# A change to a kernel

A Trainium2 kernel in Tile. Each change is traced through the code before it is run; then its result is given, and at the end why.

## The inputs

From the reference program:

~~~python
kernel_name = 'mk_gnn_resnorm_d2_gnn_r16_2f83c0'
~~~

The reference program's inputs, by name, type and shape:

~~~text
x: float32 [2500, 128]
src: int32 [82500]
dst: int32 [82500]
edge_attr_100: float32 [82500, 100]
edge_weight: float32 [82500]
L0_gnn_mlp_w1: float32 [6, 100, 128]
L0_gnn_mlp_b1: float32 [6, 128]
L0_gnn_mlp_w2: float32 [6, 128, 128]
L0_gnn_mlp_b2: float32 [6, 128]
L0_gnn_conv_w1: float32 [6, 128, 128]
L0_gnn_conv_w2: float32 [6, 128, 128]
L0_gnn_conv_b2: float32 [6, 128]
L0_gnn_lin_w: float32 [6, 128, 128]
L0_gnn_lin_b: float32 [6, 128]
L1_gnn_W1: float32 [3, 128, 128]
L1_gnn_b1: float32 [3, 128]
L1_gnn_W2: float32 [3, 128, 128]
L1_gnn_b2: float32 [3, 128]
L1_gnn_eps: float32 [3]
~~~

## The kernel

This version passes the check below. Parts that the changes do not touch are left out, as marked.

~~~python
import math
from contextlib import ExitStack
import numpy as np
import concourse.bass as bass
import concourse.tile as tile
from concourse import mybir
F32 = mybir.dt.float32
F16 = mybir.dt.float16
F8 = mybir.dt.float8e4
I32 = mybir.dt.int32
AF = mybir.ActivationFunctionType
OP = mybir.AluOpType
AX = mybir.AxisListType
PSUM = bass.MemoryType.PSUM
DRAM = bass.MemoryType.DRAM
N, E, D, G = 2500, 82500, 128, 100
L0, L1 = 6, 3
W = 125
NB = N // W
NE = 645
NTL = 68
NSP = 14
NW = NB + NSP
NG = 5
CAP = 128
R = 104
NS = NB * NW * 128
# ... lines 28 to 30 left out
EAS, W1S, W2S, XS, H1S = 2.0 ** 13, 2.0 ** 8, 64.0, 4.0, 16.0
# ... lines 32 to 42 left out
GROUPS = [g for d in range(0, NB, 2) for g in groups_of_pair(d)]
NP = len(GROUPS)
CHUNKS = [list(range(c, min(NP, c + 3))) for c in range(0, NP, 3)]
NC = len(CHUNKS)
TILES = [x for g in GROUPS for x in g]
# ... lines 48 to 53 stand in the diff
    return 512 * len(t_groups(c)) + 4 * W * len(CHUNKS[c])
def spill_ranges():
    mean = np.full((NB, NB), 72.3)
    var = np.full((NB, NB), 200.0)
    mean[np.arange(NB), np.arange(NB)], var[np.arange(NB), np.arange(NB)] = 197.0, 400.0
    total = NSP * 128
    lo, hi = np.zeros((NB, NB), int), np.zeros((NB, NB), int)
    for d in range(NB):
        for s in range(NB):
            if s < NB // 2:
                a, va, b, vb = mean[d, :s].sum(), var[d, :s].sum(), mean[d, :s + 1].sum(), var[d, :s + 1].sum()
            else:
                a, va = total - mean[d, s:].sum(), var[d, s:].sum()
                b, vb = total - mean[d, s + 1:].sum(), var[d, s + 1:].sum()
            lo[d, s] = max(0, math.floor((a - 3.5 * va ** 0.5) / 128))
            hi[d, s] = min(NSP, math.ceil((b + 3.5 * vb ** 0.5) / 128))
    return lo, hi
LO, HI = spill_ranges()
BLOCKS = {(d, m): [s for s in range(NB) if LO[d, s] <= m < HI[d, s]] for d in range(NB) for m in range(NSP)}
SPW = max(len(b) for b in BLOCKS.values()) * W + 3
def source_end(d, k):
    return W * (BLOCKS[d, k - NB][-1] + 1)
REST = 128
SEQ = [(p, b) for p in range(9) for b in range(5)] + [(REST, b) for b in range(5)]
SEQ += [(p, b) for p in range(9, 128) for b in range(5)]
def edges_of(x):
    p, b = x
# ... lines 81 to 90 stand in the diff
def tables():
    t = np.stack([LO, HI]).reshape(1, 2, NB * NB) * 128.0
    return np.broadcast_to(t, (128, 2, NB * NB)).astype(np.float32).reshape(128, 2 * NB * NB)
def spread():
    e = np.arange(128 * NE)
    return (e + (NW * 128 - E // NB) * np.minimum(e // (E // NB), NB - 1)).astype(np.float32).reshape(128, NE)
def tile_bases():
    t = [W * k if k < NB else W * BLOCKS[d, k - NB][0] for d, k in TILES]
    return np.broadcast_to(np.array(t, np.float32), (128, len(t))).copy()
def adjacency_steps():
    steps = {}
    for d in range(NB):
        for q in range(NG):
            need = [AT[d, 4 * q + 3]]
            need += [AT[d, NB + m] for m in range(NSP) if any(s // 4 == q for s in BLOCKS[d, m])]
            steps.setdefault(max(need) // 4, []).append((d, q))
# ... lines 107 to 112 stand in the diff
        for d, q in dq:
            used[d, q] = p + LAG
    spl = [x for x in TILES if x[1] >= NB]
    sp = tr = 0
    for i, (d, k) in enumerate(spl):
        last = max(used[d, s // 4] for s in BLOCKS[d, k - NB])
        sp = max(sp, sum(1 for x in spl[i:] if AT[x] // 4 <= last))
    bg = [p for p in range(NP) if not is_spill(p)]
    for i, p in enumerate(bg):
# ... lines 122 to 127 stand in the diff
        self.ctx, self.tc, self.nc, self.a, self.out = ctx, tc, tc.nc, a, out
        self.layers = L0
        self.dram = ctx.enter_context(tc.tile_pool(name="dram", bufs=1, space=DRAM))
        self.consts = ctx.enter_context(tc.tile_pool(name="consts", bufs=1))
    def ap(self, t, offset, dims):
        return bass.AP(tensor=t.tensor, offset=t.offset + offset, ap=[list(d) for d in dims])
    def const_tiles(self):
# ... lines 135 to 140 left out
        self.ident = c.tile([128, 128], F16, name="ident")
        nc.vector.tensor_scalar(self.ident, ij, 0.0, None, op0=OP.is_equal)
# ... lines 143 to 149 left out
        self.cols16 = c.tile([128, SPW], F16, name="cols16")
        nc.gpsimd.iota(self.cols16, pattern=[[1, SPW]], base=1, channel_multiplier=0,
                       allow_small_or_imprecise_dtypes=True)
        self.flags = c.tile([128, 32], F32, name="flags")
        nc.vector.memset(self.flags, 0.0)
        self.n_flags = 0
# ... lines 156 to 168 stand in the diff
        eng.dma_start(t[127:128, :E - 127 * NE], self.ap(x, 127 * NE, [[NE, 1], [1, E - 127 * NE]]))
    def load_rows(self, pool, x, dt, name):
        nc = self.nc
# ... lines 172 to 177 left out
    def cosine(self, ang, ln, hpi):
        nc, V = self.nc, self.nc.vector
        V.tensor_scalar(ang, ln, 0.0, CUTOFF, op0=OP.max, op1=OP.min)
        nc.scalar.activation(ang, ang, AF.Sin, bias=hpi, scale=-math.pi / CUTOFF)
        V.tensor_scalar(ang, ang, 1.0, 0.5, op0=OP.add, op1=OP.mult)
        V.scalar_tensor_tensor(ang, ln, CUTOFF, ang, op0=OP.is_le, op1=OP.mult)
        V.scalar_tensor_tensor(ang, ln, 0.0, ang, op0=OP.is_ge, op1=OP.mult)
    def prep(self):
        nc, tc, a, ctx = self.nc, self.tc, self.a, self.ctx
        V = nc.vector
        self.first = ExitStack()
        mp = self.first.enter_context(tc.tile_pool(name="slots", bufs=1, side="right"))
# ... lines 190 to 200 stand in the diff
        ln = pre.tile([128, NE], F32, name="ln")
        V.memset(dst_i[96:, n1:], N - 1)
        V.memset(src_i[96:, n1:], NB * W + W // 2)
# ... lines 204 to 207 left out
        tabs = pre.tile([128, 2, NB * NB], F32, name="tabs")
        nc.sync.dma_start(tabs.rearrange("p a d -> p (a d)"), a["tables"])
        even = pre.tile([128, NE], F32, name="even")
        nc.sync.dma_start(even, a["spread"])
        self.const_tiles()
        nc.gpsimd.memset(self.zero, 0.0)
        self.load_weights(pre)
        for k in range(4):
# ... lines 216 to 222 stand in the diff
            self.scatter_chunk()
    def _slots(self, pre, pp, src_i, dst_i, ln, tabs, even):
        nc, V, P = self.nc, self.nc.vector, self.nc.gpsimd
        nn = NB * NB
        def flat(name, dt=F32):
            return pre.tile([128, NE], dt, name=name)
        def wide(name):
            t = pp.tile([128, 2, 512], F32, name=name)
            return t, t.rearrange("p a b -> p (a b)")[:, :NE]
        parts = ((0, 512), (512, NE))
        ang, cut = flat("ang"), flat("cut")
        hpi = pre.tile([128, 1], F32, name="hpi")
        V.memset(hpi, math.pi / 2)
        P.tensor_scalar(ang, ln, 0.0, CUTOFF, op0=OP.max, op1=OP.min)
        nc.scalar.activation(ang, ang, AF.Sin, bias=hpi, scale=-math.pi / CUTOFF)
# ... lines 238 to 242 left out
        db, sb, rel, key, keep = flat("db"), flat("sb", F16), flat("rel", F16), flat("key", F16), flat("keep", F16)
        V.tensor_scalar(tmp, dst_i, -62.0, 1.0 / W, op0=OP.add, op1=OP.mult)
        V.tensor_scalar(db, tmp, MAGIC, MAGIC, op0=OP.add, op1=OP.subtract)
# ... lines 246 to 248 left out
        V.tensor_scalar(sb, tmp2, MAGIC, MAGIC, op0=OP.add, op1=OP.subtract)
        V.scalar_tensor_tensor(key, rel, 32.0, sb, op0=OP.mult, op1=OP.add)
        ind = pre.tile([128, NB, NE], F16, name="ind")
        tall = pre.tile([128, NB], F32, name="tall")
        tot = pre.tile([128, NB], F32, name="tot")
        for s in range(NB):
# ... lines 255 to 258 left out
            V.tensor_scalar(junk, key, float(s), None, op0=OP.is_equal, op1=OP.add, accum_out=tot[:, s:s + 1])
        eno, dist = flat("eno"), flat("dist")
        P.iota(eno, pattern=[[1, NE]], base=0, channel_multiplier=NE, allow_small_or_imprecise_dtypes=True)
        V.scalar_tensor_tensor(dist, db, -float(E // NB), eno, op0=OP.mult, op1=OP.add)
        V.memset(keep[:, 0:1], 1.0)
        V.tensor_tensor(keep[:, 1:], rel[:, 1:], rel[:, :NE - 1], op=OP.is_equal)
        here = pre.tile([128, 3, NB], F32, name="here")
# ... lines 266 to 272 left out
        def dview(r):
            return here[:, r, :, None].to_broadcast([128, NB, NB])
        def cells(name):
            t = pre.tile([128, NB, NB], F32, name=name)
            return t, t.rearrange("p d s -> p (d s)")
        hp, hflat = cells("hp")
        h2, _ = cells("h2")
        V.tensor_tensor(h2, dview(0), tot[:, None, :].to_broadcast([128, NB, NB]), op=OP.mult)
        V.tensor_tensor(tot, tall, tot, op=OP.subtract)
        V.tensor_tensor(hp, dview(1), tot[:, None, :].to_broadcast([128, NB, NB]), op=OP.mult)
        V.tensor_tensor(hp, hp, h2, op=OP.add)
        cnt = pp.tile([128, 512], F32, name="cnt")
        pfx = pp.tile([128, 512], F32, name="pfx")
        nc.tensor.matmul(pfx[:, :nn], self.upper, hflat, start=True, stop=True)
        nc.tensor.matmul(cnt[:, :nn], self.onesf, hflat, start=True, stop=True)
        pview = pfx[:, :nn].rearrange("p (d s) -> p d s", d=NB)
        init = pre.tile([128, NB], F32, name="init")
# ... lines 290 to 296 stand in the diff
        nc.scalar.activation(junk, rel, AF.Square, bias=-0.5, accum_out=f_span)
        nc.scalar.activation(junk, dist, AF.Relu, bias=-float(E // NB + SLACK - 1), accum_out=f_dist)
        base, away = flat("base"), flat("away")
        nc.scalar.activation(away, db, AF.Copy, scale=float(NW * 128), bias=float(NB * 128 - CAP - 1))
        nc.scalar.activation(base, sb, AF.Copy, scale=128.0, bias=float(CAP - NB * 128))
# ... lines 302 to 307 left out
        gap = pre.tile([128, NB, 1], F32, name="gap")
        half = NB // 2
        lut = pre.tile([128, 2, NB], F32, name="lut")
        diag = pre.tile([128, 2, NB, 128], F16, name="diag")
        _, prank = wide("prank")
        _, pspill = wide("pspill")
        _, pdiff = wide("pdiff")
        full = float(NSP * 128)
        def spills():
            yield lambda: V.tensor_scalar(overf, cnt[:, :nn], float(-CAP), 0.0, op0=OP.add, op1=OP.max)
            yield lambda: V.tensor_tensor_scan(topf, resetf, overf, 0.0, op0=OP.mult, op1=OP.add)
            yield lambda: V.tensor_scalar(gap, top[:, :, NB - 1:], -1.0, full, op0=OP.mult, op1=OP.add)
            yield lambda: V.tensor_reduce(f_over, gap.rearrange("p d o -> p (d o)"), axis=AX.X, op=OP.min)
            yield lambda: V.tensor_tensor(top[:, :, half:], top[:, :, half:], gap.to_broadcast([128, NB, half]), op=OP.add)
            yield lambda: V.tensor_tensor(offf, topf, overf, op=OP.subtract)
            for r in range(2):
                yield lambda r=r: V.tensor_tensor(h2, off, dview(r), op=OP.mult)
                yield lambda r=r: V.tensor_reduce(lut[:, r], h2.rearrange("p d s -> p s d"), axis=AX.X, op=OP.add)
# ... lines 326 to 331 stand in the diff
        def marks():
            for s in range(NB):
                for r in range(2):
                    nc.scalar.activation(diag[:, r, s, :], self.ident, AF.Copy, scale=lut[:, r, s:s + 1])
        for f in spills():
            f()
        bad = pre.tile([128, 2], F32, name="bad")
        pos = flat("pos")
        place = [(r, s) for s in range(NB) for r in range(2)]
        for s in range(NB):
            scan = pre.tile([128, NE], F16, name="scan", bufs=4)
            own = pre.tile([128, NE], F16, name="own", bufs=4)
# ... lines 344 to 349 left out
            if s == 12:
                V.tensor_reduce(f_range, tabs[:, 0], axis=AX.X, op=OP.max)
                V.tensor_scalar(f_span, f_span, -0.25 * NE, None, op0=OP.add)
                V.tensor_scalar(f_order, f_order, -1.0, float(NE - 1), op0=OP.mult, op1=OP.add)
                V.tensor_reduce(bad[:, 0:1], self.flags[:, :self.n_flags], axis=AX.X, op=OP.max)
                pb = pp.tile([128, 512], F32, name="cnt")
                nc.tensor.matmul(pb[:, 0:1], self.onesf, bad[:, 0:1], start=True, stop=True)
            if s == 14:
                V.tensor_scalar(bad[:, 0:1], pb[:, 0:1], 0.0, None, op0=OP.is_gt)
                V.tensor_scalar(bad[:, 1:2], pb[:, 0:1], 0.0, None, op0=OP.is_le)
                nc.scalar.activation(even, even, AF.Copy, scale=bad[:, 0:1])
                nc.scalar.activation(base, base, AF.Copy, scale=bad[:, 1:2])
# ... lines 362 to 374 left out
            for lo, hi in parts:
                nc.tensor.matmul(prank[:, lo:hi], self.ident, own[:, lo:hi], start=(s == 0), stop=(s == NB - 1))
        self.to_columns(pp, ang, self.meta[:, :, 2], nc.scalar.copy)
        V.scalar_tensor_tensor(pos, prank, CAP + 1.0, base, op0=OP.is_lt, op1=OP.mult)
        V.scalar_tensor_tensor(tmp, prank, bad[:, 1:2], away, op0=OP.mult, op1=OP.add)
        V.tensor_tensor(pos, pos, tmp, op=OP.add)
        self.to_columns(pp, pos, self.posq, V.tensor_copy)
    def to_columns(self, pp, t, out, copy):
# ... lines 383 to 389 left out
        copy(out[:, 640:NE], t[:, 640:NE])
    def load_weights(self, p):
        nc, c, a = self.nc, self.consts, self.a
# ... lines 393 to 401 stand in the diff
        self.w2f = p.tile([128, L0, D], F32, name="w2f")
# ... lines 403 to 427 stand in the diff
                    nc.tensor.transpose(t[:, j * W:(j + 1) * W], self.xr[b][:, j, :], self.identf[:W, :W])
                V.tensor_copy(self.hT[:, 4 * b * W:4 * (b + 1) * W], t[:, :4 * W])
            tb = pp.tile([128, 2, L0], F32, name="tb")
            for k in range(2):
                nc.tensor.transpose(tb[:, k], bc[:, k], self.identf[:L0, :L0])
            V.tensor_copy(self.cb, tb)
            aw = p.tile([G + 1, L0, D], F32, name="aw")
# ... lines 435 to 437 left out
            V.tensor_scalar(co, co, float(G), EA_MAX - 1.0, op0=OP.is_lt, op1=OP.mult)
# ... lines 439 to 441 left out
            for b, lo, hi in ((0, 0, 512), (1, 512, L0 * D)):
                nc.tensor.matmul(sw[:, b, :hi - lo], co[:G + 1], awf[:, lo:hi], start=True, stop=True)
                V.tensor_reduce(self.flag(), sw[:, b, :hi - lo], axis=AX.X, op=OP.max)
                fl = self.flags[:, self.n_flags - 1:self.n_flags]
                V.tensor_scalar(fl, fl, PRE_MAX, None, op0=OP.is_ge)
# ... lines 447 to 453 stand in the diff
            V.scalar_tensor_tensor(b2f, b2f, W2S, hi, op0=OP.mult, op1=OP.subtract)
            h1 = p.tile([2, L0, D], F32, name="b2d")
            V.tensor_tensor(h1, hi, b2f, op=OP.subtract)
            V.scalar_tensor_tensor(self.b2[:2], h1, self.identf[:2, 0:1], b2f, op0=OP.mult, op1=OP.add)
    def bank(self, kind, shape=None, dt=F32):
        tags = self.banks[kind]
        n = self.turn.get(tags, 0)
        self.turn[tags] = n + 1
        return self.ps.tile(shape or [128, 512], dt, name=f"ps_{tags[n % len(tags)]}", tag=tags[n % len(tags)])
    def open_main(self):
        nc, tc, c, ctx, V = self.nc, self.tc, self.consts, self.ctx, self.nc.vector
        self.C = c.tile([128, 4 * NP], F32, name="C")
        self.idx = c.tile([128, NB * NSP], I32, name="idx")
        self.xtab = [self.dram.tile([N, D], F32, name=f"xtab{i}") for i in range(2)]
        self.eaD = self.dram.tile([NP, 104, 1024], F16, name="eaD")
        self.STD = self.dram.tile([NC, 128, max(st_len(c) for c in range(NC))], F8, name="STD")
        self.AD = self.dram.tile([NB, 128, NB * W], F16, name="AD")
# ... lines 471 to 474 left out
        self.st = self.edge.enter_context(tc.tile_pool(name="stream", bufs=2))
        self.wk = self.edge.enter_context(tc.tile_pool(name="work", bufs=2))
        self.p0 = self.first.enter_context(tc.tile_pool(name="first", bufs=2, side="right"))
        self.bases = self.p0.tile([128, 4 * NP], F32, name="bases", bufs=1)
# ... lines 479 to 481 left out
        self.banks = {"pre": ("b0",), "w": ("b2", "b3"), "g": ("b4",), "nd": ("b5",), "agg": ("b6",), "tp": ("b1", "b7")}
        self.groups = [(l, p) for l in range(self.layers) for p in range(NP)]
        self.info = {}
        self.xs = {}
        self.xready = set()
        self.later = {}
    def make_x(self, l, b):
        nc, V = self.nc, self.nc.vector
# ... lines 490 to 500 stand in the diff
        V.tensor_tensor(xl, x32f, xh, op=OP.subtract)
        self.xs[l, b] = (xh, xl)
        for lo, hi in ((0, 112), (112, W)):
            nc.sync.dma_start(self.ap(self.xtab[l % 2], (4 * b * W + lo) * D, [[D, hi - lo], [W * D, 4], [1, D]]), x32[lo:hi])
        self.xready.add((l, b))
    def load_edges(self, k):
        nc, er = self.nc, self.er[k % 4]
        if 5 * k >= len(SEQ):
            return
        p, _ = SEQ[5 * k]
        ea = self.a["ea"]
        if p == REST:
            nc.sync.dma_start(er[:127, :, :G], self.ap(ea, 640 * G, [[NE * G, 127], [G, 5], [1, G]]))
        elif p < 127:
            nc.sync.dma_start(er[:, :, :G], self.ap(ea, p * NE * G, [[G, 128], [128 * G, 5], [1, G]]))
        else:
            n = edges_of((p, 4))
            nc.sync.dma_start(er[:, :4, :G], self.ap(ea, p * NE * G, [[G, 128], [128 * G, 4], [1, G]]))
            nc.sync.dma_start(er[:n, 4, :G], self.ap(ea, (p * NE + 512) * G, [[G, n], [1, G]]))
    def scatter_chunk(self):
        nc, tc = self.nc, self.tc
        k, b = divmod(self.scattered, 5)
        x = SEQ[self.scattered]
        o = 5 * x[0]
        self.scattered += 1
        er, n = self.er[k % 4], edges_of(x)
# ... lines 527 to 536 stand in the diff
    def prep_load(self, c):
        nc = self.nc
        while self.scattered < bound(GROUPS[CHUNKS[c][-1]][-1][0]):
            self.scatter_chunk()
        rw = self.p0.tile([128, 12, R], F32, name="rw", bufs=2)
        for j, p in enumerate(CHUNKS[c]):
            g = GROUPS[p]
            for i, n in ((0, 4),) if g[0][0] == g[3][0] else ((0, 2), (2, 2)):
                s0 = g[i][0] * NW + g[i][1]
                ld = nc.sync.dma_start(rw[:, 4 * j + i:4 * j + i + n, :],
                                       self.ap(self.rows, s0 * 128 * R, [[R, 128], [128 * R, n], [1, R]]))
                self.tc.add_to_no_dep_group("rows", ld.ins)
        self.rw[c] = rw
    def prep_cols(self, c):
        nc, V = self.nc, self.nc.vector
        rw = self.rw[c]
        n = 4 * len(CHUNKS[c])
        o = 4 * CHUNKS[c][0]
        lo = self.p0.tile([128, 3, 12], F32, name="loc", bufs=3)
        V.scalar_tensor_tensor(lo[:, 0, :n], rw[:, :n, G + 1], EAS, self.bases[:, o:o + n], op0=OP.mult, op1=OP.subtract)
        nc.scalar.activation(self.C[:, o:o + n], rw[:, :n, G + 3], AF.Copy)
        a = 0
        while a < n:
# ... lines 560 to 563 left out
            V.tensor_scalar(lo[:, 1, a:b], rw[:, a:b, G + 2], EAS, float(-W * d), op0=OP.mult, op1=OP.add)
            a = b
        for j, p in enumerate(CHUNKS[c]):
# ... lines 567 to 570 left out
        self.loc[c] = lo
        self.ew[c] = self.st.tile([104, 3, 2, 512], F16, name="ew", bufs=3)
        self.ST[c] = self.st.tile([128, self.stw], F8, name="ST", bufs=6)
    def views(self, l, p):
        c = p // 3
        ST = self.ST[l * NC + c]
        tg = t_groups(c)
        s0 = 512 * len(tg) + 4 * W * (p % 3)
        S = ST[:, s0:s0 + 4 * W].rearrange("p (k n) -> p k n", k=4)
# ... lines 580 to 591 left out
        self.pt[p] = t
    def prep_halves(self, p):
        nc, V = self.nc, self.nc.vector
        c, j = divmod(p, 3)
        ew, t = self.ew[c], self.pt.pop(p)
        nc.scalar.activation(ew[:, j, 0, :], t[:104], AF.Copy, scale=EAS)
        V.scalar_tensor_tensor(ew[:, j, 1, :], t[:104], EAS, ew[:, j, 0, :], op0=OP.mult, op1=OP.subtract)
        n = len(CHUNKS[c])
        if j == n - 1:
            nc.sync.dma_start(self.ap(self.eaD, 3 * c * 104 * 1024, [[1024, 104], [104 * 1024, n], [1, 1024]]),
                              ew[:, :n].rearrange("p a b c -> p a (b c)"))
    def prep_marks(self, p):
        V = self.nc.vector
        c, j = divmod(p, 3)
        lo = self.loc[c]
        _, S = self.views(0, p)
        for i in range(4):
            V.tensor_scalar(S[:, i, :], self.cols16[:, :W], lo[:, 1, 4 * j + i:4 * j + i + 1], None,
                            op0=OP.is_equal, saturate=False)
        if not is_spill(p):
            self.tr[p] = self.p0.tile([128, 4, 128], F16, name="tr", bufs=RING_TR)
        for i, (d, k) in enumerate(GROUPS[p]):
            if k < NB:
                r, n = self.tr[p][:, i, :], 128
            else:
                self.sp[d, k] = self.p0.tile([128, SPW], F16, name="sp", bufs=RING_SP)
                n = W * len(BLOCKS[d, k - NB]) + 3
                r = self.sp[d, k][:, :n]
            V.tensor_scalar(r, self.cols16[:, :n], lo[:, 0, 4 * j + i:4 * j + i + 1], None, op0=OP.is_equal)
    def prep_turn(self, p):
        nc = self.nc
        c = p // 3
        if not is_spill(p):
            T, _ = self.views(0, p)
            t = self.bank("tp", [128, 4, 128], F16)
# ... lines 627 to 634 stand in the diff
    def adjacency(self, d, q):
        nc = self.nc
        p = self.bank("tp")
        for b in range(4):
            s = 4 * q + b
            o = AT[d, s]
            mm = [(self.tr[o // 4][:, b, :], o)]
            for m in range(LO[d, s], HI[d, s]):
                x = (s - BLOCKS[d, m][0]) * W
                mm.append((self.sp[d, NB + m][:, x:x + 128], AT[d, NB + m]))
            for i, (t, o) in enumerate(mm):
                nc.tensor.matmul(p[:, b * W:(b + 1) * W], t, self.views(0, o // 4)[1][:, o % 4, :],
                                 start=(i == 0), stop=(i == len(mm) - 1))
        st = self.p0.tile([128, 4 * W], F16, name="ast", bufs=2)
        nc.scalar.activation(st, p[:, :4 * W], AF.Copy)
        nc.sync.dma_start(self.ap(self.AD, d * 128 * NB * W + q * 4 * W, [[NB * W, 128], [1, 4 * W]]), st)
    def load_chunk(self, l, c):
        nc = self.nc
        n = len(CHUNKS[c])
        ew = self.st.tile([104, 3, 2, 512], F16, name="ew", bufs=3)
        nc.sync.dma_start(ew[:, :n].rearrange("p a b c -> p a (b c)"),
                          self.ap(self.eaD, 3 * c * 104 * 1024, [[1024, 104], [104 * 1024, n], [1, 1024]]))
        ST = self.st.tile([128, self.stw], F8, name="ST", bufs=6)
        nc.sync.dma_start(ST[:, :st_len(c)], self.STD[c][:, :st_len(c)])
        self.ew[l * NC + c], self.ST[l * NC + c] = ew, ST
    def end_of(self, p):
# ... lines 661 to 667 stand in the diff
        for i in range(4):
            m = self.spill_at[p] + i
            nc.gpsimd.indirect_dma_start(
                out=G4[:, i, :], out_offset=None, in_=self.xtab[l % 2][:self.end_of(p), :],
                in_offset=bass.IndirectOffsetOnAxis(ap=self.idx[:, m:m + 1], axis=0))
        self.info[t]["G"] = G4
    def sA(self, t):
        nc = self.nc
        l, g = self.groups[t]
        ew = self.ew[l * NC + g // 3]
        p = self.bank("pre")
        for i, (a, b) in enumerate(((0, 0), (0, 1), (1, 0))):
            nc.tensor.matmul(p, self.w1[:, a, l, :], ew[:G + 1, g % 3, b, :], start=(i == 0), stop=(i == 2))
        self.info[t]["pre"] = p
    def sB(self, t):
# ... lines 683 to 685 left out
        nc.scalar.activation(e, f["pre"], AF.Exp, scale=1.0 / (EAS * W1S))
        f["e"] = e
    def sB2(self, t):
# ... lines 689 to 691 left out
        f["hh"] = self.wk.tile([128, 512], F16, name="hh", bufs=6)
        nc.scalar.activation(f["h"], f["e"], AF.Ln, bias=0.5, scale=0.5)
        nc.scalar.activation(f["hh"], f["e"], AF.Ln, bias=0.5, scale=0.5)
    def sC(self, t):
        f = self.info[t]
        f["hl"] = self.wk.tile([128, 512], F16, name="hl", bufs=4)
# ... lines 698 to 701 left out
    def sD(self, t):
# ... lines 703 to 705 left out
        w = self.bank("w")
        nc.tensor.matmul(w, self.ones16, self.b2[:, l, None, :].to_broadcast([128, 4, D]), start=True, stop=False)
# ... lines 708 to 714 left out
        if not is_spill(g):
            q = GROUPS[g][0][1] // 4
            p = self.bank("g")
            xh, xl = self.xs[l, q]
            T, _ = self.views(l, g)
            for j in range(4):
# ... lines 721 to 726 stand in the diff
        _, g = self.groups[t]
        f = self.info[t]
        gc = self.wk.tile([128, 4, D], F32, name="gc")
        V.tensor_tensor(gc, f["G"], self.C[:, 4 * g:4 * g + 4, None].to_broadcast([128, 4, D]), op=OP.mult)
        f["gc"] = gc
    def sE2(self, t):
        V = self.nc.vector
# ... lines 734 to 736 left out
    def sM(self, t):
        f = self.info[t]
        f["mh"] = self.wk.tile([128, 512], F16, name="mh", bufs=4)
        self.nc.scalar.activation(f["mh"], f["msg"], AF.Copy)
    def sL(self, t):
        f = self.info[t]
        f["ml"] = self.wk.tile([128, 512], F16, name="ml", bufs=3)
        self.nc.vector.tensor_tensor(f["ml"], f["msg"], f["mh"], op=OP.subtract)
    def sF(self, t):
# ... lines 746 to 748 left out
        _, S = self.views(l, g)
        for j, (d, k) in enumerate(GROUPS[g]):
            first, last = self.ends[d]
            if d % 4 == 0 and 4 * g + j == first:
                self.agg = self.bank("agg")
            o = self.agg[:, d % 4 * W:(d % 4 + 1) * W]
# ... lines 755 to 758 left out
        if d % 4 == 3 and 4 * g + 3 == self.ends[d][1]:
            self.node_stage(t, l, d // 4, self.agg)
    def node_stage(self, t, l, b, agg):
        nc, V, wk = self.nc, self.nc.vector, self.wk
        n = 4 * W
        f = {}
# ... lines 765 to 773 stand in the diff
            r = wk.tile([128, n], F32, name="nr", bufs=1)
            nc.scalar.activation(e, x2, AF.Abs, bias=cb)
            V.tensor_scalar(r, x2, cb, 0.0, op0=OP.add, op1=OP.max)
            nc.scalar.activation(e, e, AF.Exp, scale=-1.0)
            nc.scalar.activation(e, e, AF.Ln, bias=self.half, scale=0.5)
            V.tensor_tensor(r, r, e, op=OP.add)
# ... lines 780 to 786 stand in the diff
            if l + 1 < self.layers:
                self.make_x(l + 1, b)
            else:
                self.norm_first(b)
        for i, s in zip((0, 1, 2, 3, 3), (n1, n2, n3, n4, n5)):
            self.later.setdefault(t + 4 + i, []).append(s)
    def prep_step(self, u, fs):
        if 0 <= u < NP:
            for f in fs:
# ... lines 796 to 808 stand in the diff
            if 0 <= pl < NP and pl % 3 == 0:
                self.prep_load(pl // 3)
            if pl < NP:
                want = bound(max(x[0] for x in GROUPS[min(NP - 1, max(0, pl + 10))]))
                for _ in range(4):
# ... lines 814 to 819 stand in the diff
            while gq < n and gq <= t + GA:
                l, p = self.groups[gq]
                if is_spill(p):
                    if not all((l, b) in self.xready for b in range((self.end_of(p) - 1) // (4 * W) + 1)):
                        break
                    if l == 0 and gq >= t + PR:
# ... lines 826 to 828 left out
            if t == NP:
                self.first.close()
                self.late = self.ctx.enter_context(self.tc.tile_pool(name="late", bufs=1, side="right"))
                self.open_late()
            if t == n - 20:
                self.load_pairs(0, 0, self.late)
# ... lines 835 to 840 stand in the diff
                while at.get(f, 0) <= min(t + off, n - 1):
                    f(at.get(f, 0))
                    at[f] = at.get(f, 0) + 1
            self.prep_step(t + PR - LAG, (self.prep_pairs,))
# ... lines 845 to 851 stand in the diff
        self.v2 = p.tile([128, L1, D], F32, name="v2", bufs=1)
        self.vb1 = p.tile([128, L1], F32, name="vb1", bufs=1)
        self.vb2 = p.tile([128, L1, D], F32, name="vb2", bufs=1)
        self.eye = p.tile([128, L1, 2, D], F16, name="eye", bufs=1)
# ... lines 856 to 863 left out
        tb = self.bank("nd")
# ... lines 865 to 868 left out
        V.tensor_scalar(ep, ep, 1.0, None, op0=OP.add)
# ... lines 870 to 873 left out
    def norm(self, y, out, pool):
        nc, V = self.nc, self.nc.vector
        m = pool.tile([W, 4, 4], F32, name="lnm", bufs=2)
        q = pool.tile([W, 4, D], F32, name="lnq", bufs=1)
        V.tensor_reduce(m[:, 0], y, axis=AX.X, op=OP.add)
        V.tensor_scalar(m[:, 0], m[:, 0], 1.0 / D, None, op0=OP.mult)
        V.tensor_tensor(y, y, m[:, 0, :, None].to_broadcast([W, 4, D]), op=OP.subtract)
        V.tensor_tensor(q, y, y, op=OP.mult)
# ... lines 882 to 892 left out
        V = self.nc.vector
        n = v.shape[0]
        f = self.flag()[:n]
        V.tensor_scalar(tmp, v, lim, None, op0=OP.is_lt)
        V.tensor_reduce(f, tmp, axis=AX.X, op=OP.min)
# ... lines 898 to 903 left out
        nc, V, p = self.nc, self.nc.vector, self.late
# ... lines 905 to 917 left out
        nc, V = self.nc, self.nc.vector
        hh = p.tile([W, 4, D], F16, name=f"lh{b}")
        hl = p.tile([W, 4, D], F16, name=f"ll{b}")
        nc.scalar.activation(hh, h, AF.Copy, scale=H1S)
# ... lines 922 to 931 left out
        nc, V = self.nc, self.nc.vector
# ... lines 933 to 994 left out
    def verdict(self):
        nc, V = self.nc, self.nc.vector
        with self.tc.tile_pool(name="vd", bufs=1) as p, self.tc.tile_pool(name="vdp", bufs=1, space=PSUM) as pp:
# ... lines 998 to 1006 left out
    def general(self):
        nc, tc, a, V = self.nc, self.tc, self.a, self.nc.vector
        with ExitStack() as ctx:
# ... lines 1010 to 1022 left out
            hT = c.tile([128, N], F32, name="gh")
            agg = c.tile([128, N], F32, name="gagg")
# ... lines 1025 to 1033 left out
            def bank(name):
                return ps.tile([128, 512], F32, name=name)
# ... lines 1036 to 1140 left out
            for l in range(L1):
# ... lines 1142 to 1149 left out
                V.scalar_tensor_tensor(agg, hT, cols[:, 2:3], agg, op0=OP.mult, op1=OP.add)
                for b in range(NG):
                    t = bank("gt")
                    nc.tensor.matmul(t[:, :n], w[0], agg[:, b * n:(b + 1) * n], start=True, stop=True)
                    h = p.tile([128, n], F32, name="gn")
                    nc.scalar.activation(h, t[:, :n], AF.Relu, bias=cols[:, 0:1])
                    t = bank("gu")
# ... lines 1157 to 1159 left out
                    V.tensor_tensor(r, t[:W].rearrange("p (j f) -> p j f", j=4), bb[:W, None, :].to_broadcast([W, 4, D]),
# ... lines 1161 to 1168 left out
def run_net(tc, a, out, force=False, layers=L0):
    engines = {getattr(mybir.EngineType, e) for e in ("PE", "Activation", "DVE", "SP")}
    with ExitStack() as top:
        net = Net(top, tc, a, out)
        net.layers = layers
        with ExitStack() as ctx, tc.manual_schedule(engines=engines):
            net.ctx = ctx
            net.prep()
            net.weights()
            net.early.close()
# ... lines 1179 to 1184 stand in the diff
            tc.nc.vector.memset(net.flag(), 1.0)
        v = net.verdict()
        with tc.If(v > 0):
            net.general()
INPUTS = {"x": "x", "src": "src", "dst": "dst", "ea": "edge_attr_100", "edge_weight": "edge_weight",
          "w1": "L0_gnn_mlp_w1", "b1": "L0_gnn_mlp_b1", "w2": "L0_gnn_mlp_w2", "b2": "L0_gnn_mlp_b2",
          "c1": "L0_gnn_conv_w1", "c2": "L0_gnn_conv_w2", "cb2": "L0_gnn_conv_b2", "lw": "L0_gnn_lin_w",
# ... lines 1192 to 1207 left out
~~~

## The check

Each version is built for the chip and then run in the instruction-level simulator with its race detector on. The run must end, and the outputs must be finite and agree with the reference within bounds. A version can fail by a data race, a semaphore race, a deadlock, NaN or inf, wrong values, a read of memory that it has not written, or a refusal by the build. The simulator fills memory that was never written with NaN and refuses most reads of bytes that still belong to an earlier tile. Tile gives a tile its slot at its first write; tiles of one tag take their slots in the order in which the code first writes them, while other ready work may be reordered; a deadlock over slots is found when the kernel is built.

## Change 1, to the kernel above

~~~diff
--- before.py
+++ after.py
@@ -48,6 +48,8 @@
 AT = {x: o for o, x in enumerate(TILES)}
 def is_spill(p):
     return GROUPS[p][0][1] >= NB
+SPILLS = [p for p in range(NP) if is_spill(p)]
+TURNED = {p for i, p in enumerate(SPILLS) if i % 2 == 0}
 def t_groups(c):
     return [p for p in CHUNKS[c] if not is_spill(p)]
 def st_len(c):
@@ -81,10 +83,6 @@
     if p == REST:
         return 127
     return min(128, E - p * NE - 128 * b)
-def window_end(x):
-    p, b = x
-    e = E - 1 if p == REST else p * NE + 128 * b + edges_of(x) - 1
-    return (min(NB - 1, (e + NS - E) // (NW * 128)) + 1) * NW * 128
 def bound(d):
     x = (d + 1) * (E // NB) + SLACK
     return max([50] + [i + 1 for i, (p, b) in enumerate(SEQ) if p < REST and p * NE + 128 * b < x])
@@ -107,6 +105,7 @@
     return steps
 ADJ = adjacency_steps()
 LAG = 2
+PR = 5
 def ring_sizes():
     used = {}
     for p, dq in ADJ.items():
@@ -122,6 +121,7 @@
         d, k = GROUPS[p][0]
         tr = max(tr, sum(1 for x in bg[i:] if x <= used[d, k // 4]))
     return sp, tr
+SPT = 4 * max(sum(q in TURNED for q in range(p, p + PR)) for p in range(NP))
 RING_SP, RING_TR = ring_sizes()
 class Net:
     def __init__(self, ctx, tc, a, out):
@@ -156,13 +156,10 @@
     def flag(self):
         self.n_flags += 1
         return self.flags[:, self.n_flags - 1:self.n_flags]
-    def clear_rows(self, k):
-        nc = self.nc
-        for _ in range(k):
-            d = self.cleared
-            self.cleared += 1
-            nc.sync.dma_start(self.ap(self.rows, d * NW * 128 * R, [[NW * R, 128], [NW * R // 4, 4], [1, NW * R // 4]]),
-                              self.zero[:, None, :].to_broadcast([128, 4, NW * R // 4]))
+    def clear_rows(self):
+        n = NSP * R
+        for d in range(NB):
+            self.nc.sync.dma_start(self.ap(self.rows, (d * NW + NB) * 128 * R, [[n, 128], [1, n]]), self.zero)
     def load_flat(self, eng, t, x):
         eng.dma_start(t[:112], self.ap(x, 0, [[NE, 112], [1, NE]]))
         eng.dma_start(t[112:127], self.ap(x, 112 * NE, [[NE, 15], [1, NE]]))
@@ -190,11 +187,11 @@
         self.posq = mp.tile([128, NE], I32, name="posq")
         self.meta = mp.tile([128, NE, 3], F32, name="meta")
         self.er = [mp.tile([128, 5, R], F32, name=f"er{i}") for i in range(4)]
-        self.zero = mp.tile([128, NW * R // 4], F32, name="zero")
         self.rows = self.dram.tile([NS, R], F32, name="rows")
-        self.cleared, self.scattered = 0, 0
+        self.scattered = 0
         self.early = ExitStack()
         pre = self.early.enter_context(tc.tile_pool(name="pre", bufs=1))
+        self.zero = pre.tile([128, NSP * R], F32, name="zero")
         n1 = E - 127 * NE
         src_i = pre.tile([128, NE], I32, name="src_i")
         dst_i = pre.tile([128, NE], I32, name="dst_i")
@@ -216,7 +213,7 @@
             V.memset(self.er[k][:, :, G:G + 1], 1.0)
         for k in range(3):
             self.load_edges(k)
-        self.clear_rows(10)
+        self.clear_rows()
         with tc.tile_pool(name="prep", bufs=1, space=PSUM) as pp:
             self._slots(pre, pp, src_i, dst_i, ln, tabs, even)
         for _ in range(20):
@@ -290,7 +287,7 @@
         V.tensor_tensor(h2, pview, dview(0), op=OP.mult)
         V.tensor_reduce(init, h2.rearrange("p d s -> p s d"), axis=AX.X, op=OP.add)
         V.tensor_scalar(init, init, 2047.0, None, op0=OP.min)
-        f_span, f_dist, f_over, f_range, f_cross = (self.flag() for _ in range(5))
+        f_span, f_dist, f_over, f_range, f_cross, f_few = (self.flag() for _ in range(6))
         f_order = self.flag()
         junk = pre.tile([128, NE], F16, name="junka", bufs=2)
         nc.scalar.activation(junk, keep, AF.Copy, accum_out=f_order[:, 0:1])
@@ -326,6 +323,8 @@
             yield lambda: V.tensor_scalar(lut, lut, 2047.0, 0.0, op0=OP.min, op1=OP.max)
             yield lambda: V.tensor_tensor(lut[:, 1], lut[:, 1], lut[:, 0], op=OP.subtract)
             yield marks
+            yield lambda: V.tensor_reduce(f_few, cnt[:, :nn], axis=AX.X, op=OP.min)
+            yield lambda: V.tensor_scalar(f_few, f_few, -1.0, float(CAP), op0=OP.mult, op1=OP.add)
             yield lambda: V.tensor_scalar(f_over, f_over, -1.0, None, op0=OP.mult)
             yield lambda: V.tensor_tensor(h2, pview, dview(2), op=OP.mult)
             yield lambda: V.tensor_reduce(f_cross, h2.rearrange("p d s -> p (d s)"), axis=AX.X, op=OP.max)
@@ -393,9 +392,7 @@
         self.w1 = c.tile([G + 1, 2, L0, D], F16, name="w1")
         self.w2 = c.tile([128, 2, L0, D], F16, name="w2")
         self.b2 = c.tile([128, L0, D], F16, name="b2")
-        self.c1 = c.tile([128, L0, D], F32, name="c1")
-        self.c2 = c.tile([128, L0, D], F32, name="c2")
-        self.lw = c.tile([128, L0, D], F32, name="lw")
+        self.cl = [c.tile([128, 3, D], F32, name=f"cl{i}") for i in range(2)]
         self.cb = c.tile([128, 2, L0], F32, name="cb")
         self.hT = c.tile([128, N], F32, name="hT")
         self.w1f = p.tile([G + 1, L0, D], F32, name="w1f")
@@ -403,25 +400,25 @@
         self.b2f = p.tile([2, L0, D], F32, name="b2f")
         self.bc = p.tile([L0, 2, D], F32, name="bc")
         self.xr = [p.tile([W, 4, D], F32, name=f"xr{b}") for b in range(NG)]
-        nc.sync.dma_start(self.c1, a["c1"].rearrange("l g f -> g l f"))
+        self.load_nodes(0)
         for b in range(NG):
             for lo, hi in ((0, 112), (112, W)):
                 nc.sync.dma_start(self.xr[b][lo:hi], self.ap(a["x"], (4 * b * W + lo) * D, [[D, hi - lo], [W * D, 4], [1, D]]))
         nc.sync.dma_start(self.w1f[:G], a["w1"].rearrange("l g f -> g l f"))
         nc.sync.dma_start(self.w1f[G:], self.ap(a["b1"], 0, [[L0 * D, 1], [D, L0], [1, D]]))
         nc.sync.dma_start(self.w2f, a["w2"].rearrange("l g f -> g l f"))
-        for t, n in ((self.c2, "c2"), (self.lw, "lw")):
-            nc.sync.dma_start(t, a[n].rearrange("l g f -> g l f"))
         nc.sync.dma_start(self.b2f, self.ap(a["b2"], 0, [[0, 2], [D, L0], [1, D]]))
         nc.sync.dma_start(self.bc[:, 0], a["cb2"])
         nc.sync.dma_start(self.bc[:, 1], a["lb"])
+    def load_nodes(self, l):
+        for k, n in enumerate(("c1", "c2", "lw")):
+            self.nc.sync.dma_start(self.cl[l % 2][:, k], self.a[n][l])
     def weights(self):
         nc, c, V = self.nc, self.consts, self.nc.vector
         w1f, w2f, b2f, bc = self.w1f, self.w2f, self.b2f, self.bc
         self.ones16 = c.tile([128, 128], F16, name="ones16")
         V.memset(self.ones16, 1.0)
         with self.tc.tile_pool(name="wl", bufs=1) as p, self.tc.tile_pool(name="wp", bufs=1, space=PSUM) as pp:
-            V.tensor_scalar(self.c1, self.c1, XS, None, op0=OP.mult)
             for b in range(NG):
                 t = pp.tile([128, 512], F32, name="px", bufs=2)
                 for j in range(4):
@@ -447,7 +444,6 @@
             for w, f, s in ((self.w1, w1f, W1S), (self.w2, w2f, W2S)):
                 V.tensor_scalar(w[:, 0], f, s, None, op0=OP.mult)
                 V.scalar_tensor_tensor(w[:, 1], f, s, w[:, 0], op0=OP.mult, op1=OP.subtract)
-            V.tensor_scalar(self.c2, self.c2, 1.0 / (W2S * XS), None, op0=OP.mult)
             V.memset(self.b2, 0.0)
             hi = p.tile([2, L0, D], F16, name="b2h")
             V.tensor_scalar(hi, b2f, W2S, None, op0=OP.mult)
@@ -490,11 +486,11 @@
         p = self.bank("nd")
         for j in range(4):
             s = 4 * b + j
-            nc.tensor.matmul(p[:W, j * D:(j + 1) * D], self.hT[:, s * W:(s + 1) * W], self.c1[:, l, :],
+            nc.tensor.matmul(p[:W, j * D:(j + 1) * D], self.hT[:, s * W:(s + 1) * W], self.cl[l % 2][:, 0],
                              start=True, stop=True)
         x32 = self.wk.tile([W, 4, D], F32, name="x32", bufs=1)
         x32f = x32.rearrange("p j f -> p (j f)")
-        nc.scalar.activation(x32f, p[:W], AF.Copy)
+        nc.scalar.activation(x32f, p[:W], AF.Copy, scale=XS)
         xh = self.wk.tile([W, 4 * D], F16, name=f"xh{b}")
         xl = self.wk.tile([W, 4 * D], F16, name=f"xl{b}")
         V.tensor_copy(xh, x32f)
@@ -527,10 +523,8 @@
         if b == 0:
             nc.scalar.activation(er[:, :, G + 1:], self.meta[:, o:o + 5, :], AF.Copy)
             self.load_edges(k + 3)
-            if self.cleared < NB:
-                self.clear_rows(1)
         i = nc.gpsimd.indirect_dma_start(
-            out=self.rows[:window_end(x), :], out_offset=bass.IndirectOffsetOnAxis(ap=self.posq[:n, o + b:o + b + 1], axis=0),
+            out=self.rows, out_offset=bass.IndirectOffsetOnAxis(ap=self.posq[:n, o + b:o + b + 1], axis=0),
             in_=er[:n, b, :], in_offset=None)
         tc.declare_no_dep(i.ins, group="rows", reason="slots are unique, and a window is read once its edges are in")
         tc.add_to_no_dep_group("rows", i.ins)
@@ -627,8 +621,23 @@
             for i in range(4):
                 nc.tensor.transpose(t[:, i, :], self.tr[p][:, i, :], self.ident)
             nc.scalar.activation(T, t, AF.Copy, saturate=False)
+        elif p in TURNED:
+            self.turn_spills(p, (0, 1))
         if p == CHUNKS[c][-1]:
             nc.sync.dma_start(self.STD[c][:, :st_len(c)], self.ST[c][:, :st_len(c)])
+    def turn_spills(self, p, js):
+        nc = self.nc
+        for j in js:
+            d, k = GROUPS[p][j]
+            n = len(BLOCKS[d, k - NB])
+            t = self.bank("tp", [128, 8, 128], F16)
+            for b in range(n):
+                nc.tensor.transpose(t[:, b, :], self.sp[d, k][:, b * W:b * W + 128], self.ident)
+            self.spT[d, k] = self.p0.tile([128, 7, 128], F8, name="spT", bufs=SPT)
+            nc.scalar.activation(self.spT[d, k][:, :n], t[:, :n], AF.Copy, saturate=False)
+    def prep_rest(self, p):
+        if p in TURNED:
+            self.turn_spills(p, (2, 3))
     def prep_pairs(self, p):
         for d, q in ADJ.get(p, ()):
             self.adjacency(d, q)
@@ -661,7 +670,7 @@
         return max(source_end(d, k) for d, k in GROUPS[p])
     def sG(self, t):
         l, p = self.groups[t]
-        if not is_spill(p):
+        if not is_spill(p) or (l == 0 and p in TURNED):
             return
         nc = self.nc
         G4 = self.wk.tile([128, 4, D], F32, name="G", bufs=4)
@@ -721,6 +730,16 @@
                 o = p[:, j * D:(j + 1) * D]
                 nc.tensor.matmul(o, T[:W, j, :], xh[:, j * D:(j + 1) * D], start=True, stop=False)
                 nc.tensor.matmul(o, T[:W, j, :], xl[:, j * D:(j + 1) * D], start=False, stop=True)
+            f["G"] = p.rearrange("p (j f) -> p j f", j=4)
+        elif l == 0 and g in TURNED:
+            p = self.bank("g")
+            for j, (d, k) in enumerate(GROUPS[g]):
+                o = p[:, j * D:(j + 1) * D]
+                T = self.spT.pop((d, k))
+                mm = [(b, s, x) for b, s in enumerate(BLOCKS[d, k - NB]) for x in range(2)]
+                for i, (b, s, x) in enumerate(mm):
+                    nc.tensor.matmul(o, T[:W, b, :], self.xs[0, s // 4][x][:, s % 4 * D:(s % 4 + 1) * D],
+                                     start=(i == 0), stop=(i == len(mm) - 1))
             f["G"] = p.rearrange("p (j f) -> p j f", j=4)
     def sE(self, t):
         V = self.nc.vector
@@ -765,9 +784,9 @@
         h = self.hT[:, b * n:(b + 1) * n]
         def n1():
             f["ag"] = wk.tile([128, n], F32, name="ag", bufs=1)
-            V.tensor_copy(f["ag"], agg[:, :n])
+            V.tensor_scalar(f["ag"], agg[:, :n], 1.0 / (W2S * XS), None, op0=OP.mult)
             f["x2"] = self.bank("nd")
-            nc.tensor.matmul(f["x2"][:, :n], self.c2[:, l, :], f["ag"], start=True, stop=True)
+            nc.tensor.matmul(f["x2"][:, :n], self.cl[l % 2][:, 1], f["ag"], start=True, stop=True)
         def n2():
             x2, cb = f["x2"][:, :n], self.cb[:, 0, l:l + 1]
             e = wk.tile([128, n], F32, name="na", bufs=1)
@@ -780,7 +799,7 @@
             f["s"] = r
         def n3():
             f["lin"] = self.bank("nd")
-            nc.tensor.matmul(f["lin"][:, :n], self.lw[:, l, :], f["s"], start=True, stop=True)
+            nc.tensor.matmul(f["lin"][:, :n], self.cl[l % 2][:, 2], f["s"], start=True, stop=True)
         def n4():
             V.scalar_tensor_tensor(h, f["lin"][:, :n], self.cb[:, 1, l:l + 1], h, op0=OP.add, op1=OP.add)
         def n5():
@@ -796,13 +815,13 @@
                 f(u)
     def edge_layers(self):
         n = len(self.groups)
-        self.ST, self.ew, self.rw, self.loc, self.tr, self.sp, self.pt = {}, {}, {}, {}, {}, {}, {}
+        self.ST, self.ew, self.rw, self.loc, self.tr, self.sp, self.pt, self.spT = {}, {}, {}, {}, {}, {}, {}, {}
         self.stw = max(st_len(c) for c in range(NC))
         self.spill_at = {p: 4 * i for i, p in enumerate(p for p in range(NP) if is_spill(p))}
         self.ends = {d: (min(AT[d, k] for k in range(NW)), max(AT[d, k] for k in range(NW))) for d in range(NB)}
         gq = 0
         at = {}
-        LD, GA, PR = 5, 5, 7
+        LD, GA = 5, 5
         self.info = {t: {} for t in range(n)}
         for t in range(-LD - PR - 3, n + 12):
             pl = t + PR + LD
@@ -814,6 +833,9 @@
                     if self.scattered < want:
                         self.scatter_chunk()
             self.prep_step(t + PR - 1, (self.prep_halves, self.prep_turn))
+            l, p = divmod(t, NP)
+            if t >= 0 and p == NP // 2 and l + 1 < self.layers:
+                self.load_nodes(l + 1)
             u = t + 7
             if NP <= u < n and self.groups[u][1] % 3 == 0:
                 self.load_chunk(self.groups[u][0], self.groups[u][1] // 3)
@@ -835,6 +857,7 @@
             if t == NP:
                 self.banks.update(g=("b4", "b7"), pre=("b0", "b1"))
             late = t >= NP
+            self.prep_step(t + PR - 1, (self.prep_rest,))
             for off, f in ((5 if late else 3, self.sA), (4 if late else 3, self.sB), (-2, self.sM),
                            (4 if late else 3, self.sB2), (-1, self.sE), (-3, self.sL), (-1, self.sE2), (0, self.sD),
                            (-4, self.sF), (2 if late else 1, self.sC)):
@@ -845,7 +868,7 @@
             self.prep_step(t + PR, (self.prep_rows, self.prep_marks))
             for s in self.later.pop(t, []):
                 s()
-        assert not self.later and self.scattered == len(SEQ) and self.cleared == NB
+        assert not self.later and self.scattered == len(SEQ)
     def open_late(self):
         nc, a, p, V = self.nc, self.a, self.late, self.nc.vector
         self.v1 = p.tile([128, L1, D], F32, name="v1", bufs=1)
@@ -1179,6 +1202,8 @@
             net.open_main()
             for b in range(NG):
                 net.make_x(0, b)
+                for _ in range(5):
+                    net.scatter_chunk()
             net.edge_layers()
             net.dense_layers()
         if force:
~~~

### Trace

1. The diff, hunk by hunk.
   - New `SPILLS` and `TURNED` (every second spill group). `window_end` is removed. `PR` moves to module level, 7 to 5. New `SPT`.
   - `clear_rows` zeroes only the spill windows, in one go. `zero` moves from pool `slots` to `pre` and becomes [128, 1456] F32.
   - A new flag `f_few` reads PSUM `cnt`.
   - `c1`, `c2`, `lw` (six layers each) become two tiles `cl0`, `cl1` of [128, 3, 128], filled by `load_nodes(l)` into `cl[l % 2]`.
   - The scales move: `XS` into the copy in `make_x`, and 1/(W2S*XS) into `n1`.
   - The scatter destination becomes all of `self.rows`.
   - `turn_spills`/`prep_rest`: transposes into the "tp" banks and an F8 tag `spT`. In layer 0, turned groups skip the gather and use matmuls into bank "g".
   - `load_nodes(l + 1)` is called at `p == NP // 2`. `run_net` adds 25 early scatters.

2. `clear_rows`. n = 14*104 = 1456, and 128*1456 = 186368 = 14*128*104, exactly the spill windows of one d. The offset `(d * NW + NB) * 128 * R` starts at window 20 of 34; for d = 19 it ends at NS. Are the 20 main windows filled by edges alone? Each holds CAP = 128 rows, so its cell needs at least 128 edges. The table puts overflow at 72.3 with variance 200, so a count is near 200 and its lowest plausible value (five sigma, 70.7) near 129.6. A smaller count makes `f_few` = 128 - min positive, which enters the flags. Closed for ordinary draws.

3. `f_few` order. `spills()` runs in full before the s loop, while `pb` reuses tag "cnt" only at s == 12, where the flags are also reduced. The read precedes that reuse, and VectorE may read PSUM. Closed.

4. Scatter into all of `rows`. Does a scatter still follow the clears? The clears never enter group "rows", and a whole-tensor write overlaps each of them, so Tile keeps the WAW edges. `prep_load` is added to the group without its own `declare_no_dep`, and it overlaps every scatter issued earlier. Those scatters precede it in the code and wait on earlier `er` loads, so no cycle appears.

5. `spT` width. Is seven blocks enough? For a row with its diagonal in the right half, the left sources give lo/hi: s3 1/4, s4 1/4, s5 1/5, s6 2/5, s7 2/6, s8 3/7, s9 3/7; s2 is 0/3. Window m = 3 holds s3..s9, seven. With the diagonal at s0, m = 4 holds s3..s9, seven again. The PSUM tile [128, 8, 128] F16 is 2048 B, one bank. The last transpose ends at column 125*6 + 128 = 878 = 7*125 + 3, the width that `prep_marks` wrote. Not every row is worked, but those worked fit.

6. `spT` slots. At iteration t, `prep_turn` writes group t+4 before `sD(t)` pops group t. Live groups are t..t+4, five, which is the window in `SPT` with PR = 5, four tiles per group. The late halves from `prep_rest` also come before sD. The slot a new tile takes was last read by an sD at an earlier step. Closed.

7. Turned matmuls. `T[:W, b, :]` has K = 125 and M = 128, and the rhs is [125, 128] F16 from `xs[0, s // 4]`. All five `make_x(0, b)` calls run before `edge_layers`. Each column group j has its own start and stop and finishes before the next begins; the Trainium skill's PSUM page says a cleared bit leaves data in place, so finished columns survive the next start. `sE` at offset -1 drains "g" before the next `sD`. Closed.

8. Scales. XS = 4 and W2S = 64 are powers of two, so moving them only shifts exponents. Closed.

9. `cl`. Who writes `cl[1]` before its first read? `load_weights` calls only `load_nodes(0)`, which fills `cl[0]`. The sole other call is `if t >= 0 and p == NP // 2 and l + 1 < self.layers: self.load_nodes(l + 1)`. A pair of d has 2*34/4 = 17 groups, ten pairs give NP = 170, so `cl[1]` is first written at t = 85.

10. The first reader of `cl[1]`. `node_stage` runs inside sF: `if d % 4 == 3 and 4 * g + 3 == self.ends[d][1]`. For b = 0 that is d = 3, the end of the second pair, group 33. sF has offset -4, so it runs in iteration 37. The stages go to `self.later` at `t + 4 + i`, with i = 3 for n5: 33 + 4 + 3 = 40. There n5 runs `if l + 1 < self.layers: self.make_x(l + 1, b)`, so `make_x(1, 0)`, which multiplies by `self.cl[l % 2][:, 0]` with l = 1: `cl[1]`.

11. Could the order in `groups_of_pair`, left out, delay that beyond 85? `GROUPS` lists the pairs in order, so d = 3 lies in the first 34 groups whatever the order inside a pair. b = 1 ends at group 67 and reaches `make_x(1, 1)` at t = 74, also before 85. Two node blocks thus read layer 1's c1 before its load is issued. Tile orders a read after writes already traced; a later write becomes only WAR.

12. Layer 1 onward. `make_x(2, 0)` comes at t = 170 + 40 = 210 while `load_nodes(2)` comes at 255, so `cl[0]` would still hold layer 0's c1: stale and finite. That comes after the layer 1 read. In the reverse direction, `cl[1]` is last read for layer 1 shortly after t = 340, well before t = 425 overwrites it.

13. Space. `consts` shrinks by 9216 - 3072 = 6144 B and the right side by 3536 B. `spT` at 896 B times 12 (if three turned groups fall in five) adds 10752 B. Growth would then be near 1 KiB, and the full total cannot be formed with lines left out.

14. Weighing. The clears, the transposes and the slot counts hold as far as printed. The read of `cl[1][:, 0]` at iteration 40, 45 steps before its only write, is fixed by program order and met on every schedule. The stale weights of later layers come second. Expected: a read of never-written SBUF in `make_x(1, 0)`.

Verdict before the run: it reads memory that it has not written, or goes out of bounds (chance of passing: 4 in 100).

### Result

The version read memory that it had not written, or went out of bounds.

~~~text
RuntimeError: Attempt to read data for sbuf tensor cl1_116 (id: 30) accessed memory that's uninitialized
~~~

## Trying a fix

Steps 9 to 11 found it: `cl1` in the message is `cl[1]`, read by `make_x(1, 0)` at t = 40 but loaded at 85. The load must follow the old tile's last `n3`, at p = 5, and precede p = 40; p = 17 also cures step 12.

~~~diff
--- before.py
+++ after.py
@@ -835,5 +835,5 @@
             self.prep_step(t + PR - 1, (self.prep_halves, self.prep_turn))
             l, p = divmod(t, NP)
-            if t >= 0 and p == NP // 2 and l + 1 < self.layers:
+            if t >= 0 and p == NP // 10 and l + 1 < self.layers:
                 self.load_nodes(l + 1)
             u = t + 7
~~~

With NP = 170 the load falls at p = 17 of every layer: 23 iterations before the first `make_x` of the next layer and 12 after the last `n3` on the tile it overwrites. No tile or byte is added, and the moved loads wait on no matmul traced later, so no cycle arises. What remains is a fault after t = 40 that the first run never reached, such as wrong values; the steps on slots and scales make that less likely. Chance of passing: 86 in 100.

The patched version passed the check.

The run confirms the load at p = 17, not each bound alone; no chip ran it. The patch cures both the missing and the stale weights, and gives up only the later load point. "p = 17 of every layer" is false: `l + 1 < self.layers` leaves out the last, and layer 0's load has no older `n3`. "precede p = 40" is too strict: at p = 40 the load still comes before that iteration's stages.

## Why change 1 failed

Tile orders a read after writes already traced; a later write gives it no data. Before the change, `load_weights` loaded all six layers of `c1` ahead of any use.

The stale weights break the same bound: a slot must be refilled before its new layer's first read. The other bound, a refill after the old layer's last read, held in the failing version.

A chip would be harmed too (not run): the matmul would take whatever bytes lay in `cl[1]`, and blocks 0 and 1 of layers 2 to 5 would use a `c1` two layers old.

The trace in hindsight. The forecast was right, and by the true cause: steps 9 to 11 decided it.

One phrase is false: step 14, "45 steps before its only write". The write at t = 85 is the first of three; `load_nodes(3)` and `load_nodes(5)` also fill `cl[1]`, at 425 and 765.

Step 12's stale layer 2 weights are real in the failing version, though its run stopped before them. The patched version lacks that fault: it loads layer 2 at 187, after layer 0's last `n3` at 175 and before 210.

Step 10 takes group 33 as the end of d = 3, which rests on the left-out `groups_of_pair`; so do p = 5 and p = 40 in the fix. Step 4 rested on a guess about how Tile's group keeps its edges, step 13 on an open space total, and step 5 on the rows worked. The patched version's pass settles these for the check only.

To carry over. When resident per-layer weights become a two-slot ring, compare each slot's load step with the earliest reader of the next layer, including one that starts while the current layer still runs, and with the last reader of the old one.
